# Filler transposes on the tensor queue from the end of the QKV phase into the first attention step

A Trainium2 kernel in raw Bass, reviewed for correctness before it was run.

## The reference

~~~python
import numpy as np
import jax
import jax.numpy as jnp
def _softmax(x, axis=-1):
    return jax.nn.softmax(x, axis=axis)
def _gelu(x):
    return jax.nn.gelu(x, approximate=True)
def _silu(x):
    return jax.nn.silu(x)
def _sigmoid(x):
    return jax.nn.sigmoid(x)
def _layernorm(x, axis=-1, eps=1e-05):
    m = jnp.mean(x, axis=axis, keepdims=True)
    v = jnp.var(x, axis=axis, keepdims=True)
    return (x - m) / jnp.sqrt(v + eps)
def _scatter_add(tgt, idx, src, axis=0):
    return tgt.at[idx].add(src)
def _segment_sum(src, seg, n):
    return jax.ops.segment_sum(src, seg, n)
kernel_name = 'mk_cond_seq_d1_seqx_r2_b22e02'
def setup_inputs(seed: int=0):
    np.random.seed(seed)
    _w = jnp.asarray
    def _rec_inputs():
        import jax
        import jax.numpy as jnp
        _rk = jax.random.key(seed)
        x = 1.648e-05 + 1 * jax.random.normal(jax.random.fold_in(_rk, 1), (2, 2048, 576), jnp.float32)
        _lenS = 2048 - jax.random.randint(jax.random.fold_in(_rk, 7), (2,), 0, max(1, 2048 // 4) + 1, jnp.int32)
        _lenS2 = 2048 - jax.random.randint(jax.random.fold_in(_rk, 8), (2,), 0, max(1, 2048 // 4) + 1, jnp.int32)
        cond_1152 = 0.00914911 + 1.00357 * jax.random.normal(jax.random.fold_in(_rk, 11), (2, 576), jnp.float32)
        return (x, cond_1152)
    x, cond_1152 = _rec_inputs()
    def _L0_cond_setup():
        import jax, jax.numpy as jnp
        import numpy as np
        B, L, C = (8, 512, 576)
        H = 16
        D = C // H
        FF = int(C * 4.0)
        EPS = 1e-06
        def _layernorm(x):
            mu = jnp.mean(x, axis=-1, keepdims=True)
            var = jnp.mean(jnp.square(x - mu), axis=-1, keepdims=True)
            return (x - mu) * jax.lax.rsqrt(var + EPS)
        def _modulate(x, shift, scale):
            return x * (1.0 + scale) + shift
        def _attention(h, W_qkv, b_qkv, W_proj, b_proj):
            b, l, c = h.shape
            qkv = h @ W_qkv + b_qkv
            qkv = qkv.reshape(b, l, 3, H, D)
            q, k, v = (qkv[:, :, 0], qkv[:, :, 1], qkv[:, :, 2])
            scale = D ** (-0.5)
            scores = jnp.einsum('blhd,bmhd->bhlm', q * scale, k)
            attn = jax.nn.softmax(scores, axis=-1)
            o = jnp.einsum('bhlm,bmhd->blhd', attn, v).reshape(b, l, c)
            return o @ W_proj + b_proj
        key = jax.random.key(seed)
        ks = jax.random.split(key, 12)
        s = 0.02
        return {'x': jax.random.normal(ks[0], (B, L, C), jnp.float32), 'c': jax.random.normal(ks[1], (B, 1, C), jnp.float32), 'W_qkv': jax.random.normal(ks[2], (C, 3 * C), jnp.float32) * s, 'b_qkv': jnp.zeros((3 * C,), jnp.float32), 'W_proj': jax.random.normal(ks[3], (C, C), jnp.float32) * s, 'b_proj': jnp.zeros((C,), jnp.float32), 'W_fc1': jax.random.normal(ks[4], (C, FF), jnp.float32) * s, 'b_fc1': jnp.zeros((FF,), jnp.float32), 'W_fc2': jax.random.normal(ks[5], (FF, C), jnp.float32) * s, 'b_fc2': jnp.zeros((C,), jnp.float32), 'W_ada': jax.random.normal(ks[6], (C, 6 * C), jnp.float32) * s, 'b_ada': jnp.zeros((6 * C,), jnp.float32)}
    _L0_cond_all = _L0_cond_setup()
    _L0_cond_in = {k: v for k, v in _L0_cond_all.items() if k in ('W_qkv', 'b_qkv', 'W_proj', 'b_proj', 'W_fc1', 'b_fc1', 'W_fc2', 'b_fc2', 'W_ada', 'b_ada')}
    del _L0_cond_all
    return {'x': x, 'cond_1152': cond_1152, 'L0_cond_W_qkv': _L0_cond_in['W_qkv'], 'L0_cond_b_qkv': _L0_cond_in['b_qkv'], 'L0_cond_W_proj': _L0_cond_in['W_proj'], 'L0_cond_b_proj': _L0_cond_in['b_proj'], 'L0_cond_W_fc1': _L0_cond_in['W_fc1'], 'L0_cond_b_fc1': _L0_cond_in['b_fc1'], 'L0_cond_W_fc2': _L0_cond_in['W_fc2'], 'L0_cond_b_fc2': _L0_cond_in['b_fc2'], 'L0_cond_W_ada': _L0_cond_in['W_ada'], 'L0_cond_b_ada': _L0_cond_in['b_ada']}
def reference(x, cond_1152, L0_cond_W_qkv, L0_cond_b_qkv, L0_cond_W_proj, L0_cond_b_proj, L0_cond_W_fc1, L0_cond_b_fc1, L0_cond_W_fc2, L0_cond_b_fc2, L0_cond_W_ada, L0_cond_b_ada):
    import jax
    import jax.numpy as jnp
    def _L0_cond_ref(x, c, W_qkv, b_qkv, W_proj, b_proj, W_fc1, b_fc1, W_fc2, b_fc2, W_ada, b_ada):
        import jax, jax.numpy as jnp
        import numpy as np
        B, L, C = (8, 512, 576)
        H = 16
        D = C // H
        FF = int(C * 4.0)
        EPS = 1e-06
        def _layernorm(x):
            mu = jnp.mean(x, axis=-1, keepdims=True)
            var = jnp.mean(jnp.square(x - mu), axis=-1, keepdims=True)
            return (x - mu) * jax.lax.rsqrt(var + EPS)
        def _modulate(x, shift, scale):
            return x * (1.0 + scale) + shift
        def _attention(h, W_qkv, b_qkv, W_proj, b_proj):
            b, l, c = h.shape
            qkv = h @ W_qkv + b_qkv
            qkv = qkv.reshape(b, l, 3, H, D)
            q, k, v = (qkv[:, :, 0], qkv[:, :, 1], qkv[:, :, 2])
            scale = D ** (-0.5)
            scores = jnp.einsum('blhd,bmhd->bhlm', q * scale, k)
            attn = jax.nn.softmax(scores, axis=-1)
            o = jnp.einsum('bhlm,bmhd->blhd', attn, v).reshape(b, l, c)
            return o @ W_proj + b_proj
        ada = jax.nn.silu(c) @ W_ada + b_ada
        shift_msa, scale_msa, gate_msa, shift_mlp, scale_mlp, gate_mlp = jnp.split(ada, 6, axis=-1)
        h = _modulate(_layernorm(x), shift_msa, scale_msa)
        x = x + gate_msa * _attention(h, W_qkv, b_qkv, W_proj, b_proj)
        h = _modulate(_layernorm(x), shift_mlp, scale_mlp)
        mlp = jax.nn.gelu(h @ W_fc1 + b_fc1, approximate=True) @ W_fc2 + b_fc2
        x = x + gate_mlp * mlp
        return x
    x = _L0_cond_ref(x, cond_1152[:, None, :], L0_cond_W_qkv, L0_cond_b_qkv, L0_cond_W_proj, L0_cond_b_proj, L0_cond_W_fc1, L0_cond_b_fc1, L0_cond_W_fc2, L0_cond_b_fc2, L0_cond_W_ada, L0_cond_b_ada)
    return x
_drawn_inputs = setup_inputs
def setup_inputs(seed=0):
    import zlib
    import numpy as np
    out = dict(_drawn_inputs(seed))
    spreads = {'L0_cond_b_qkv': (0.0, 0.61),
     'L0_cond_b_proj': (0.0, 0.1),
     'L0_cond_b_fc1': (0.0, 0.426),
     'L0_cond_b_fc2': (0.0, 0.271),
     'L0_cond_b_ada': (0.0, 0.1)}
    factors = {}
    for name, (base, spread) in spreads.items():
        noise = np.random.default_rng([zlib.crc32(name.encode()), seed]).standard_normal(out[name].shape)
        drawn = base * np.exp(spread * noise) if base else spread * noise
        out[name] = jnp.asarray(drawn.astype(out[name].dtype))
    for name, factor in factors.items():
        out[name] = (out[name] * factor).astype(out[name].dtype)
    return out
~~~

## The kernel before

This version passed the check below.

Parts that the change does not touch are left out, as marked.

~~~python
from contextlib import ExitStack
import numpy as np
import concourse.bass as bass
from concourse import mybir
F = mybir.dt.float32
R = mybir.dt.float32r
ALU = mybir.AluOpType
ACT = mybir.ActivationFunctionType
AX = mybir.AxisListType
B = 2
L = 2048
C = 576
H = 16
D = 36
FF = 2304
T = B * L
EPS = 1e-6
SCALE = float(D) ** -0.5
CH = 512
NCH = T // CH
HCH = NCH // 2
KT = 5
NF = 2 * C // 128
HALF = C // 2
VW = D + 1
NH = B * H
LK = L // 2
ROWS = 46
UQ = 8
# ... lines 30 to 43 left out
class Scope:
    def __init__(self, nc, ctx, tag, top, side="left"):
        self.nc, self.ctx, self.tag, self.top, self.side = nc, ctx, tag, top, side
    def sb(self, name, shape, dt=F):
        return self.ctx.enter_context(self.nc.sbuf_tensor(f"{self.tag}_{name}", shape, dt, side=self.side))
    def ps(self, name, shape):
        return self.ctx.enter_context(self.nc.psum_tensor(f"{self.tag}_{name}", shape, F))
    def sem(self, name):
        return self.top.enter_context(self.nc.semaphore(f"{self.tag}_s_{name}"))
# ... lines 53 to 200 left out
class Ahead:
    def __init__(self, S, hh, hl, b1, new, kf):
# ... lines 203 to 207 left out
        G = FF // 6
# ... lines 209 to 253 left out
def program(nc, x, cond, W_qkv, b_qkv, W_proj, b_proj, W_fc1, b_fc1, W_fc2, b_fc2, W_ada, b_ada, out):
    xf = x.rearrange("b l c -> (b l) c")
    of = out.rearrange("b l c -> (b l) c")
    def dram(name, shape):
        return nc.dram_tensor(name, shape, F, kind="Internal").ap()
# ... lines 259 to 271 left out
    with ExitStack() as top:
        P = Scope(nc, top, "g", top)
        ident = P.sb("ident", [128, 128])
        adaT = P.sb("adaT", [128, 6, KT, 2])
        eps = P.sb("eps", [128, 1])
        bq = P.sb("bq", [128, NF])
        sc = P.sb("sc", [128, KT, 2])
        with ExitStack() as late:
            with ExitStack() as both:
                Q = Scope(nc, both, "q", top)
# ... lines 282 to 290 left out
                with ExitStack() as ctx:
                    tile = phase_qkv(nc, Scope(nc, ctx, "a", top), ident, adaT, eps, bq, sc, qs0, ks0, qb0, hh0, lo0,
                                     mx, gd, xf, cond, W_ada, b_ada, W_qkv, b_qkv, qkh, qkl, vd)
                E = Scope(nc, late, "e", top, "right")
# ... lines 295 to 297 left out
                with ExitStack() as ctx:
                    U = Scope(nc, ctx, "w", top)
                    stg, gt, w1 = [U.sb(f"stg{i}", [128, C]) for i in range(2)], U.sb("gt", [128, 2, C]), GatedWeights(U, 1)
                Z = Scope(nc, both, "z", top)
# ... lines 302 to 304 left out
                with ExitStack() as last:
                    W = Prefetch(Scope(nc, last, "w", top), stg, gt, [w0, w1], ah0, al0)
                    with ExitStack() as ctx:
                        rest = phase_attention(nc, Scope(nc, ctx, "b", top), W, tile, ident, qs0, ks0, qb0, k1, mx,
                                               gd, md, W_proj, b_proj, xf, qkh, qkl, vd, ot, sm, rm)
                    N = Ahead(Scope(nc, late, "n", top, "right"), [hh0, ah0], [lo0, al0],
                              mx[:, :, :].rearrange("p q k -> p (q k)")[:, 0:FF // 128], new, kf)
                    with ExitStack() as ctx:
                        phase_proj(nc, Scope(nc, ctx, "c", top), W, rest, first, N, ident, ks0, adaT, eps, xf, ot, sm, rm,
                                   W_fc1, b_fc1, hth, htl, hw, y1)
                with ExitStack() as ctx:
                    phase_mlp(nc, Scope(nc, ctx, "d", top), first, N, gd, hth, htl, hw, y1, y2, of, W_fc1, b_fc1, W_fc2,
                              b_fc2)
def phase_qkv(nc, A, ident, adaT, eps, bq, sc, qs0, ks0, qb0, hh0, lo0, mx, gd, xf, cond, W_ada,
              b_ada, W_qkv, b_qkv, qkh, qkl, vd):
    VS = (2, 3, 4, 5)
    UN = NF + 8
# ... lines 322 to 357 left out
    s_x, s_wq, s_wv = A.sems("x", 2), A.sems("wq", KT), A.sems("wv", KT)
    s_cond, s_ident, s_cz = A.sem("cond"), A.sem("ident"), A.sem("cz")
    s_ct, s_sc, s_am0, s_row0 = A.sem("ct"), A.sem("sc"), A.sem("am0"), A.sem("row0")
    s_vhi, s_vlo, s_qhi, s_qlo = A.sem("vhi"), A.sem("vlo"), A.sem("qhi"), A.sem("qlo")
# ... lines 362 to 374 left out
    V, QK = slice(2 * C, 3 * C), slice(0, 2 * C)
# ... lines 376 to 527 left out
    def tensor(e):
        def prepare(c, n):
# ... lines 530 to 536 left out
            for t in range(4):
                ins = e.transpose(pt[i % 2][:, t * 128:t * 128 + 128], xn[:, t, kt * 128:kt * 128 + 128], ident[:, :])
            ins.then_inc(s_tp, 1)
        def modulation(vi, p):
# ... lines 541 to 543 left out
                if vi == 1:
                    e.wait_ge(s_row, 3)
                elif vi > 1:
                    e.wait_ge(s_ad, vi - 1)
                for kt in range(KT):
                    n = 128 if kt < 4 else 64
                    for j in range(2):
                        ins = e.matmul(sp[j][64 * j:64 * j + 2, 0:HALF], sc[0:n, kt, :],
                                       wa[0:n, kt, j * HALF:(j + 1) * HALF], start=kt == 0, stop=kt == KT - 1)
                ins.then_inc(s_am, 1)
            elif p == 9 and v in (3, 4):
                e.wait_ge(s_row, 3 * vi + 3)
                for kt in range(KT):
                    ins = e.transpose(sp[0][:, kt * 2:kt * 2 + 2], row[:, kt * 128:kt * 128 + 128], ident[0:2, 0:2])
                ins.then_inc(s_tr, 1)
        def score_max(n):
            qb, k = n // 2, n % 2
            if n == 0:
                e.wait_ge(s_row, 12)
                e.wait_ge(s_q0, 128)
                e.wait_ge(s_hf, KT * NCH)
            queries, keys = slice(qb * 128, qb * 128 + 128), slice(k * 512, k * 512 + 512)
            for a in range(2):
                r = slice(64 * a, 64 * a + D)
                if n > 1:
                    e.wait_ge(s_mx, 2 * n - 3 + a)
                e.matmul((pt if n % 2 else sp)[a][:, :], qs0[r, queries], ks0[r, keys], start=True, stop=True).then_inc(s_s, 1)
        def max_rows():
            e.wait_ge(s_nm, 1)
            e.wait_ge(s_mx, 4 * UQ)
            e.transpose(sp[0][0:4, 0:128], nm[:, :], ident[:, :]).then_inc(s_mt, 1)
        def product(c, u, pairs, out):
            n = c * UN + u
            if n:
                e.wait_ge(s_lo, KT * (c + 1))
            if n >= 4:
                evacuated(e, n - 4)
            for k, (w, a) in enumerate(pairs):
                if n == 8 and k % 3 == 0:
                    e.wait_ge(s_qhi, k // 3 + 1)
                    e.wait_ge(s_qlo, k // 3 + 1)
                ins = e.matmul(out, w, a, start=k == 0, stop=k == 13)
            ins.then_inc(s_mm, 1)
        def first_products():
            pairs = [passes_t(wh, wl, wm, wr, hh[0], lo[0], slice(2 * C + u % 2 * HALF, 2 * C + (u % 2 + 1) * HALF),
                              slice(u // 2 * 128, u // 2 * 128 + 128)) for u in range(4)]
            for kt in range(KT):
                if kt == 0:
                    idle(8)
                e.wait_ge(s_hh, kt + 1)
                e.wait_ge(s_vhi, kt + 1)
                e.wait_ge(s_vlo, kt + 1)
                if kt == 4:
                    e.wait_ge(s_lo, KT)
                for u in range(4):
                    for k in (3 * kt, 3 * kt + 1):
                        w, a = pairs[u][k]
                        ins = e.matmul(pm[u][:, 0:HALF], w, a, start=k == 0, stop=k == 13)
                    if kt == KT - 1:
                        ins.then_inc(s_mm, 1)
                if kt < 3:
                    prepare(0, 7 + kt)
                if kt < 4:
                    e.wait_ge(s_lo, kt + 1)
                    for u in range(4):
                        w, a = pairs[u][3 * kt + 2]
                        e.matmul(pm[u][:, 0:HALF], w, a, start=False, stop=False)
        def idle(n):
            for _ in range(n):
                e.transpose(sp[1][:, 0:128], ident[:, :], ident[:, :])
        def first_modulation():
            for kt in range(KT):
                if kt == 1:
                    idle(12)
                n = 128 if kt < 4 else 65
                e.wait_ge(s_wq[kt], 16 if kt < 4 else 32)
                for j in (0, 2, 1, 3):
                    r = 64 * (j // 2)
                    ins = e.matmul(pm[j][r:r + 2, 0:HALF], sc[0:n, kt, :], wa0[kt][0:n, j * HALF:(j + 1) * HALF],
                                   start=kt == 0, stop=kt == KT - 1)
            ins.then_inc(s_am0, 1)
        def turn_modulation():
            e.wait_ge(s_row0, 7)
            for kt in range(KT):
                ins = e.transpose(sp[0][:, kt * 66:kt * 66 + 66], row0[:, kt * 128:kt * 128 + 128], ident[0:66, 0:66])
            ins.then_inc(s_am0, 1)
        e.wait_ge(s_ident, 2)
        idle(8)
        e.wait_ge(s_cond, 16)
        for kt in range(KT):
            ins = e.transpose(cT[:, kt, :], row[:, kt * 128:kt * 128 + 128], ident[0:2, 0:2])
        ins.then_inc(s_ct, 1)
        idle(8)
        e.wait_ge(s_sc, 5)
        first_modulation()
        e.wait_ge(s_ident, 3)
        for n in range(7):
            prepare(0, n)
        turn_modulation()
        for c in range(NCH):
            h, l = hh[c % 2], lo[c % 2]
            for k, (kind, n) in enumerate(steps(c)):
                if kind == "qk":
                    vi, p = mod_step(c, n)
                    if vi is not None:
                        modulation(vi, p)
                for m in maxima(c, kind, n):
                    score_max(m)
                if (c, kind, n) == (NCH - 1, "qk", 5):
                    max_rows()
                if (c, kind, n) == (0, "v", 0):
                    first_products()
                elif (c, kind, n) == (0, "v", 1):
                    pass
                elif kind == "qk":
                    product(c, 8 + n, passes(wh, wl, wm, wr, h, l, slice(n * 128, n * 128 + 128), slice(0, CH)),
                            pm[(c * UN + 8 + n) % 4][:, :])
                else:
                    for n2 in range(2):
                        u = 2 * n + n2
                        product(c, u, passes_t(wh, wl, wm, wr, h, l, slice(2 * C + n2 * HALF, 2 * C + (n2 + 1) * HALF),
                                               slice(n * 128, n * 128 + 128)), pm[(c * UN + u) % 4][:, 0:HALF])
                if c + 1 < NCH:
                    for p in step(c, k):
                        prepare(c + 1, p)
    def vector(e):
        def prepare(c, n):
            i = c % 2
            if n < 2:
                e.wait_ge(s_x[i], 16 * (c // 2 + 1))
                if c:
                    e.wait_ge(s_tp, KT * c)
                for t in range(2 * n, 2 * n + 2):
                    for g in range(2):
                        e.bn_stats(st[:, t, g, :], xin[i][:, t, g * HALF:(g + 1) * HALF]).then_inc(s_bn, 1)
            if n == 1:
                for t in range(4):
                    e.wait_ge(s_bn, 8 * c + 2 * t + 2)
                    e.bn_aggr(mv[:, t, :], st[:, t, :, :]).then_inc(s_st, 1)
                e.wait_ge(s_sd, c + 1)
                e.reciprocal(rs[:, :], sd[:, :]).then_inc(s_rs, 1)
            elif n in (2, 3):
                e.wait_ge(s_rs, c + 1)
                for t in range(2 * n - 4, 2 * n - 2):
                    for a, z, d in ((0, C, 0), (512, C, C)):
                        ins = e.tensor_scalar(xn[:, t, d:d + z - a], xin[i][:, t, a:z], mv[:, t, 0:1], rs[:, t:t + 1],
                                              ALU.subtract, ALU.mult)
                if n == 3:
                    ins.then_inc(s_xn, 1)
            elif 5 <= n < 10:
                kt = n - 5
                k = c * KT + kt
                j = k % 2
                e.wait_ge(s_hf, k + 1)
                if c > 1:
                    e.wait_ge(s_mm, UN * (c - 1))
                if k > 2:
                    e.tensor_copy(hh[i][:, kt, :], hf[j][:, :]).then_inc(s_hh, 1)
                e.wait_ge(s_hh, k + 1)
                if kt < 4:
                    e.tensor_tensor(lo[i][:, kt, :], hf[j][:, :], hh[i][:, kt, :].bitcast(F), ALU.subtract).then_inc(
                        s_lo, 1)
                else:
                    e.tensor_tensor(hh[i][64:128, kt, :], hf[j][64:128, :], hh[i][64:128, kt, :].bitcast(F),
                                    ALU.subtract).then_inc(s_lo, 1)
        def modulation(vi, p):
            v = VS[vi]
            if p == 3:
                e.wait_ge(s_am, vi + 1)
                e.wait_ge(s_bad, 32 * (vi + 1))
                if vi == 1:
                    e.wait_ge(s_gd, 16)
                elif vi > 1:
                    e.wait_ge(s_tr, vi - 1)
                for j in range(2):
                    e.tensor_tensor(row[:, j * HALF:(j + 1) * HALF], sp[j][64 * j:64 * j + 2, 0:HALF],
                                    bad[:, j * HALF:(j + 1) * HALF], ALU.add).then_inc(s_row, 1)
                e.wait_ge(s_row, 3 * vi + 2)
                e.tensor_copy(row[:, C:640], row[:, 512:C]).then_inc(s_row, 1)
            elif p == 9 and v in (3, 4):
                e.wait_ge(s_tr, vi)
                e.tensor_scalar(adaT[:, v, :, :].rearrange("p k b -> p (k b)"), sp[0][:, 0:10],
                                1.0 if v == 4 else 0.0, None, ALU.add).then_inc(s_ad, 1)
        def first_modulation():
            e.wait_ge(s_am0, 1)
            e.wait_ge(s_row0, 1)
            for j in range(2):
                e.tensor_copy(row0[0:2, j * HALF:(j + 1) * HALF], pm[j][0:2, 0:HALF]).then_inc(s_row0, 1)
            e.tensor_copy(row0[0:2, C:640], pm[1][0:2, HALF - 64:HALF]).then_inc(s_row0, 1)
            e.wait_ge(s_am0, 2)
            turned = sp[0][:, 0:66 * KT].rearrange("p (k r) -> p k r", r=66)
            for v in range(2):
                e.tensor_scalar(adaT[:, v, :, :], turned[:, :, 64 * v:64 * v + 2], 1.0 if v else 0.0, None,
                                ALU.add).then_inc(s_row0, 1)
        e.memset(row[:, C:640], 0.0).then_inc(s_cz, 1)
        e.memset(eps[:, :], EPS).then_inc(s_cz, 1)
        e.memset(row0[:, :], 0.0).then_inc(s_row0, 1)
        e.wait_ge(s_sc, 1)
        e.tensor_scalar(e1[:, :, :], ex[:, :, :], 1.0, None, ALU.add).then_inc(s_sc, 1)
        e.wait_ge(s_sc, 2)
        e.reciprocal(rc[:, :, :], e1[:, :, :]).then_inc(s_sc, 1)
        e.wait_ge(s_sc, 3)
        e.wait_ge(s_ct, 1)
        e.tensor_tensor(sc[:, :, :], cT[:, :, :], rc[:, :, :], ALU.mult).then_inc(s_sc, 1)
        e.wait_ge(s_sc, 4)
        e.memset(sc[64:65, 4, :], 1.0).then_inc(s_sc, 1)
        for n in range(5):
            prepare(0, n)
        first_modulation()
        for kt in range(KT):
            low(e, kt, V, sv, s_vhi, s_vlo)
            prepare(0, 5 + kt)
        for c in range(NCH):
            for k, (kind, n) in enumerate(steps(c)):
                if kind == "qk":
                    vi, p = mod_step(c, n)
                    if vi is not None:
                        modulation(vi, p)
                for m in maxima(c, kind, n):
                    for a in range(2):
                        e.wait_ge(s_s, 2 * m + a + 1)
                        k4 = m % 2 * 2 + a
                        e.tensor_reduce(mx[:, m // 2, k4:k4 + 1], (pt if m % 2 else sp)[a][:, :], AX.X, ALU.max).then_inc(
                            s_mx, 1)
                if (c, kind, n) == (NCH - 1, "qk", 4):
                    e.wait_ge(s_mx, 4 * UQ)
                    e.tensor_reduce(nm[:, :], mx[:, 0:4, :], AX.X, ALU.max, negate=True).then_inc(s_nm, 1)
                elif (c, kind, n) == (NCH - 1, "qk", 6):
                    e.wait_ge(s_mt, 1)
                    e.tensor_copy(mh[:, :], sp[0][0:4, 0:128]).then_inc(s_mh, 1)
                    e.wait_ge(s_mh, 1)
                    e.tensor_tensor(ml[:, :], sp[0][0:4, 0:128], mh[:, :].bitcast(F), ALU.subtract).then_inc(s_mh, 1)
                if kind == "qk" and not last(c, kind, n):
                    ft, j = c * NF + n, n % 2
                    e.wait_ge(s_tf, ft + 1)
                    e.tensor_tensor(tl[j][:, :], tf[j][:, :], th[j][:, :].bitcast(F), ALU.subtract).then_inc(s_tl, 1)
                elif kind == "v":
                    for n2 in range(2):
                        u = 2 * n + n2
                        e.wait_ge(s_mm, c * UN + u + 1)
                        if n2 == 0:
                            if c == 0 and n == 0:
                                e.wait_ge(s_bv, 32)
                            if n == 0 and c > 1:
                                e.wait_ge(s_vo[c % 2], 16 * (c // 2))
                        e.tensor_tensor(vx[c % 2][:, n2 * H // 2:(n2 + 1) * H // 2, n, 0:D],
                                        pm[(c * UN + u) % 4][:, 0:HALF].rearrange("p (h d) -> p h d", d=D),
                                        bv[:, n2 * HALF:(n2 + 1) * HALF].rearrange("p (h d) -> p h d", d=D),
                                        ALU.add).then_inc(s_vc, 1)
                    if c == 0:
                        for kt in range(n if n < 2 else n + 1, n + 2 if n else 1):
# ... lines 795 to 851 left out
    def gpsimd(e):
        def ones(i):
            e.memset(vx[i][:, :, :, D:D + 1].rearrange("p h t o -> p (h t) o"), 1.0).then_inc(s_on, 1)
        e.memset(ident[:, :], 0.0).then_inc(s_ident, 1)
        e.wait_ge(s_ident, 1)
        e.affine_select(out=ident[:, :], in_=ident[:, :], compare_op=ALU.not_equal, fill=1.0, base=0,
                        pattern=[[-1, 128]], channel_multiplier=1).then_inc(s_ident, 1)
        e.wait_ge(s_ident, 2)
# ... lines 860 to 875 left out
def phase_attention(nc, A, W, tile, ident, qs0, ks0, qb0, k1, mx, gd, md, W_proj, b_proj, xf, qkh, qkl, vd,
                    ot, sm, rm):
    NB = 2
    NP = 8
    G = NH * 32
    NHB = G // 2
    NBLK = G // 8
    W0 = 24
    LAST = NHB // 2 - 8
    THERE = 2 * UQ
# ... lines 886 to 909 left out
    todo = THERE
    for hb in range(NHB + 1):
        s = Step()
        s.hb, s.last = hb, None
        s.b = hb // 2 if hb % 2 == 0 else None
        s.late = plan[-1].last if plan else 1
        s.units, s.scores = [], []
        for kind in ("mx", "st", "st", "mx"):
            if kind == "st" and hb < NHB:
                x = 4 * hb + 2 * len(s.scores)
                s.scores.append((x, use("st", x), use("st", x + 1)))
            elif kind == "mx" and todo < 32 * NH:
# ... lines 922 to 926 left out
        s.ready = s.b - LAST - 1 if s.b is not None and LAST < s.b <= LAST + KT else None
        s.now = hb - 1 if hb else None
        s.block = (hb - 5) // 4 if hb > 4 and hb % 4 == 1 else None
        s.sums = (hb - 7) // 4 if hb > 6 and hb % 4 == 3 else None
        s.summed = (hb - 11) // 4 if hb > 10 and hb % 4 == 3 else None
        s.inverse = (hb - 12) // 4 if hb > 11 and hb % 4 == 0 else None
        s.inverted = (hb - 14) // 4 if hb > 13 and hb % 4 == 2 else None
        s.divide = (hb - 16) // 4 if hb > 15 and hb % 4 == 0 else None
        s.over = (hb - 17) // 4 if hb > 16 and hb % 4 == 1 else None
        plan.append(s)
    def bank(k):
# ... lines 938 to 948 left out
        if h:
            e.wait_ge(sem, 128 * h)
    def rows_there(e, p):
        h, u = divmod(p, 4)
        if p:
            e.wait_ge(s_m[h % NB], 64 * (4 * (h // NB) + u + (h % NB)))
    def weight(b):
        j, r = divmod(b - W0, 4) if b is not None else (-1, 0)
        return divmod(j, KT) if 0 <= j < 2 * KT and r == 0 else (None, None)
    def before(s, n):
        return None if s.b is None else s.b - n
    def sync(e):
        def load(h, rows, q, k, sem):
            i, b, hd = h % NB, h // H, h % H
            if h == 1:
                e.wait_ge(s_one, 1)
            else:
                e.wait_ge(s_st, 64 * (h - 1))
            if h == H:
                tile.stored(e)
            loaded(e, h - 1, sem)
            for dst, r, src, f0, n, t, w in rows(q[i], k[i], qkh, qkl, hd * D, C + hd * D, b * L):
                e.dma_start(dst[r:r + n, :].bitcast(F), src[f0:f0 + n, t:t + w]).then_inc(sem, 16)
        def load_v(h):
            if h > 1:
                e.wait_ge(s_pv, 32 * (h - 1))
            e.dma_start(vs[h % 2][:, :, :].rearrange("p k d -> p (k d)"), vd[h, :, :]).then_inc(s_v[h % 2], 16)
        def max_rows(p):
            h, u = divmod(p, 4)
            for j, m in enumerate((mh, ml)):
                e.wait_ge(s_mh, 2 * p - 1 + j)
                e.dma_start(md[j, :, :], m[:, :].bitcast(F)).then_inc(s_md, 16)
            e.wait_ge(s_md, 32 * p)
            for j in range(2):
                for r in (ROWS - 2 + j, 64 + ROWS - 2 + j):
                    e.dma_start(qb[h % NB][r:r + 1, u * 512:u * 512 + 512].bitcast(F),
                                md[j, :, :].rearrange("(b c) t -> c b t", b=4)[0:4, :, :]).then_inc(s_m[h % NB], 16)
        load_v(0)
        for b in range(2):
            e.dma_start(W.gt[:, b, :], gd[0, b, :].partition_broadcast(128)).then_inc(W.s_bc, 16)
            e.dma_start(W.gb[:, b, :], b_proj.partition_broadcast(128)).then_inc(W.s_bc, 16)
        tile.store(e, qkh, qkl)
        for s in plan:
            i, kt = weight(s.b)
            if i is not None:
                if i == 1 and kt < 2:
                    e.wait_ge(W.w[0].lo, KT)
                W.w[i].load(e, kt, W.stg, W_proj)
            if s.late is not None:
                max_rows(s.late)
            if s.inverse is not None:
                W.inverse_out(e, s.inverse, rm)
            if s.hb < NHB:
                h, r = divmod(s.hb, 16)
                if r == 0 and h + 1 < NH:
                    load(h + 1, rows_a, qa, ka, s_qa)
                if r == 8 and h + 1 < NH:
                    load(h + 1, rows_b, qb, kb, s_qb)
                if r == 4 and h + 1 < NH:
                    load_v(h + 1)
            if s.over is not None:
                W.store(e, s.over, ot)
            if s.block is not None:
                W.sums_out(e, s.block, sm)
            if s.sums is not None:
                W.sums_in(e, s.sums, sm)
            if s.inverted is not None:
                W.inverse_in(e, s.inverted, rm)
            if s.b == LAST - 2:
                for i in range(2):
                    e.wait_ge(s_o[i], 16 * NBLK // 4)
                W.load_tokens(e, 0, W.oi, ot)
            elif s.b == LAST + 1:
                W.load_x(e, 0, W.x1, xf)
        e.wait_ge(s_qa, 128 * (NH - 1))
        e.wait_ge(s_qb, 128 * (NH - 1))
        for i in range(NB):
            e.wait_ge(s_m[i], 64 * (4 * NH // NB - 1 + i))
        for i in range(2):
            e.wait_ge(s_v[i], 16 * NH // 2)
        e.wait_ge(W.s_a[0], 48)
        e.wait_ge(W.s_x[0], 16)
        e.wait_ge(W.s_bc, 64)
        e.wait_ge(W.s_sr, 16 * (NBLK - 1))
        e.wait_ge(W.s_rb, 16 * (NBLK - 3))
        for w in W.w:
            w.loaded(e)
    def tensor(e):
        def score_max(n, *slots):
            h, k = divmod(n, 32)
            q, c, i = k // 2, k % 2, h % NB
            queries, keys = slice(q * 128, q * 128 + 128), slice(c * 512, c * 512 + 512)
            if k == 0:
                loaded(e, h, s_qa)
            for a in range(2):
                r = slice(64 * a, 64 * a + D)
                bank_free(e, slots[a])
                e.matmul(bank(slots[a])[:, :], qa[i][r, queries], ka[i][r, keys], start=True, stop=True).then_inc(s_s, 1)
        def scores_t(x, *slots):
            h, p, j = x // 64, x // 16, x % 16 // 2
            i = h % NB
            if j == 0:
                loaded(e, h, s_qb)
                rows_there(e, p)
            keys, queries = slice(j * 128, j * 128 + 128), slice(p % 4 * 512, p % 4 * 512 + 512)
            for a in range(2):
                r = slice(64 * a, 64 * a + 64)
                bank_free(e, slots[a])
                e.matmul(bank(slots[a])[:, :], ka[i][r, keys], qa[i][r, queries], start=True, stop=False)
            for a in range(2):
                r = slice(64 * a, 64 * a + ROWS)
                e.matmul(bank(slots[a])[:, :], kb[i][r, keys], qb[i][r, queries], start=False, stop=True).then_inc(s_st, 1)
        def products(g):
            h, blk, j = g // 32, g // 8, g % 8
            if g % 32 == 0:
                e.wait_ge(s_v[h % 2], 16 * (h // 2 + 1))
            if g == 0:
                e.wait_ge(tile.s_tf, NCH * NF)
            elif j == 0:
                e.wait_ge(s_oa, 2 * blk)
            e.wait_ge(s_p, 2 * g + 2)
            for a in range(2):
                ins = e.matmul(op[64 * a:64 * a + VW, :], vs[h % 2][:, j + 8 * a, :],
                               pt[g % NP][:, a * 512:a * 512 + 512], start=j == 0, stop=j == 7)
            ins.then_inc(s_pv, 1)
        for s in plan:
            for u in s.units[0:1]:
                score_max(*u)
            for x in s.scores:
                scores_t(*x)
            for u in s.units[1:2]:
                score_max(*u)
            if s.now is not None:
                products(2 * s.now)
                products(2 * s.now + 1)
    def vector(e):
        def score_max(n, *slots):
            p, k = n // UQ, n % 32
            if p > 4:
                e.wait_ge(s_nm, p - 3)
            m, c = 2 * (n - THERE), k % 2
            for a in (0, 1) if c else (1, 0):
                src = bank(slots[a])[:, :]
                if c or a:
                    e.wait_ge(s_s, m + a + 1)
                else:
                    e.wait_ge(s_cp, m // 4 + 1)
                    src = early[:, :]
                col = 2 * c + a
                e.tensor_reduce(mx[:, k // 2, col:col + 1], src, AX.X, ALU.max).then_inc(s_mx, 1)
        def row_max(p):
            e.wait_ge(s_nm, p)
            if p > 1:
                e.wait_ge(s_mx, 2 * (UQ * (p + 1) - THERE))
                e.wait_ge(s_mt, p - 1)
            q = p % 4 * 4
            e.tensor_reduce(nm[:, 0:4], mx[:, q:q + 4, :], AX.X, ALU.max, negate=True).then_inc(s_nm, 1)
            e.wait_ge(s_nm, p + 1)
            if p > 1:
                e.wait_ge(s_mh, 2 * p - 2)
            e.transpose(nt[:, :], nm[:, :]).then_inc(s_mt, 1)
            e.wait_ge(s_mt, p)
            rows_there(e, p - 1)
            e.tensor_copy(mh[:, :], nt[:, :]).then_inc(s_mh, 1)
            e.wait_ge(s_mh, 2 * p - 1)
            e.tensor_tensor(ml[:, :], nt[:, :], mh[:, :].bitcast(F), ALU.subtract).then_inc(s_mh, 1)
        e.memset(nm[:, :], 0.0).then_inc(s_nm, 1)
        row_max(1)
        for s in plan:
            if s.block is not None:
                i = s.block % 2
                e.wait_ge(s_pv, 8 * (s.block + 1))
                if s.block > 1:
                    e.wait_ge(s_oc, s.block - 1)
                e.tensor_copy(oa[i][:, :], op[64:64 + VW, :]).then_inc(s_oa, 1)
                e.tensor_copy(ob[i][:, :], op[0:VW, :]).then_inc(s_oa, 1)
            if s.hb == 0:
                tile.low(e)
            for u in s.units:
                score_max(*u)
                if u[0] % UQ == UQ - 1:
                    row_max(u[0] // UQ)
            if s.summed is not None:
                W.invert(e, s.summed)
    def scalar(e):
        def first_out(n, slot, _):
            m = 2 * (n - THERE)
            e.wait_ge(s_s, m + 1)
            if m:
                e.wait_ge(s_mx, m - 2)
            e.activation(early[:, :], bank(slot)[:, :], ACT.Copy).then_inc(s_cp, 1)
        def exps(x, k):
            g, a = divmod(x, 2)
            e.wait_ge(s_st, x + 1)
            if g >= NP and a == 0:
                e.wait_ge(s_pv, g - NP + 1)
            e.activation(pt[g % NP][:, a * 512:a * 512 + 512], bank(k)[:, :], ACT.Exp, scale=SCALE).then_inc(s_p, 1)
        for s in plan:
            if s.hb == 0:
                tile.evict(e)
            for u in s.units[0:1]:
                first_out(*u)
            for x, *slots in s.scores:
                for a in range(2):
                    exps(x + a, slots[a])
            i, kt = weight(before(s, 2))
            if i is not None:
                W.w[i].high(e, kt, W.stg)
            kt = plan[s.hb - 1].ready if s.hb else None
            if kt is not None:
                e.wait_ge(W.s_a[0], 48)
                e.activation(W.ah[:, kt, :], W.oi[:, kt, :], ACT.Copy).then_inc(W.s_ah, 1)
    def gpsimd(e):
        def low(kt):
            e.wait_ge(W.s_ah, kt + 1)
            if kt == 0:
                e.wait_ge(s_st, 64 * (NH - 1))
            if kt < 4:
                e.tensor_tensor(W.al[:, kt, :], W.oi[:, kt, :], W.ah[:, kt, :].bitcast(F), ALU.subtract).then_inc(
                    W.s_al, 1)
            else:
                e.wait_ge(W.s_al, kt)
                e.wait_ge(W.s_xg, 4)
                e.tensor_tensor(W.ah[64:128, kt, :], W.oi[64:128, kt, :], W.ah[64:128, kt, :].bitcast(F),
                                ALU.subtract).then_inc(W.s_al, 1)
                e.wait_ge(W.s_al, KT)
        def bias(t):
            e.wait_ge(W.s_x[0], 16)
            e.tensor_tensor(W.x1[:, t, :], W.x1[:, t, :], W.gb[:, 0, :], ALU.add).then_inc(W.s_xg, 1)
        e.memset(kb[1].bitcast(F), 1.0).then_inc(s_one, 1)
        e.wait_ge(s_one, 1)
        for w in W.w:
            w.zero(e)
        e.wait_ge(W.s_bc, 64)
        for b in range(2):
            e.tensor_tensor(W.gb[:, b, :], W.gb[:, b, :], W.gt[:, b, :], ALU.mult).then_inc(W.s_gb, 1)
        e.wait_ge(W.s_gb, 2)
        for s in plan:
            if s.divide is not None:
                W.divide(e, s.divide)
            if s.block is not None:
                i = s.block % 2
                e.wait_ge(s_oa, 2 * s.block + 2)
                if s.block > 3:
                    e.wait_ge(s_o[i], 16 * (s.block // 2 - 1))
                e.tensor_tensor(oc[s.block % 4][:, :], oa[i][:, :], ob[i][:, :], ALU.add).then_inc(s_oc, 1)
            i, kt = weight(before(s, 1))
            if i is not None:
                W.w[i].gate(e, kt, W.stg, W.gt)
            i, kt = weight(before(s, 2))
            if i is not None:
                W.w[i].low(e, kt, W.stg)
            if s.b is not None and LAST + 2 <= s.b < LAST + 2 + KT:
                kt = s.b - LAST - 2
                if kt < 4:
                    bias(kt)
                low(kt)
    with nc.Block() as block:
# ... lines 1207 to 1212 left out
def phase_proj(nc, A, W, rest, first, N, ident, ks0, adaT, eps, xf, ot, sm, rm, W_fc1, b_fc1, hth, htl, hw,
# ... lines 1214 to 1216 left out
    NR = 9
# ... lines 1218 to 1234 left out
    SPARE = NCH - 1
# ... lines 1236 to 1382 left out
    def tensor(e):
        for kind, c, n in work():
            i, k = c % 2, c * KT + n
            if kind == "back":
                e.wait_ge(s_xn, 4 * (c + 1))
                turned_free(e, kind, k)
                for t in range(4):
                    ins = e.transpose(pt[place[kind, k] % 4][:, t * 128:t * 128 + 128],
                                      xn[:, t, n * 128:n * 128 + 128], ident[:, :])
                ins.then_inc(s_tb, 1)
            elif kind == "fc1":
# ... lines 1394 to 1573 left out
def phase_mlp(nc, A, first, N, gd, hth, htl, hw, y1, y2, of, W_fc1, b_fc1, W_fc2, b_fc2):
    NT = FF // 2 // 128
    FH = FF // 2
    G3 = FH // 3
    NN = 2 * NCH
# ... lines 1579 to 1598 left out
    ORDER = [0, NCH - 1] + list(range(1, NCH - 1))
    s_af, s_ah, s_al, s_f2, s_ug, s_y = (A.sem("af"), A.sem("ah"), A.sem("al"), A.sem("f2"),
                                               A.sem("ug"), A.sem("y"))
    DONE = 5
# ... lines 1603 to 1631 left out
    GROUP = 6
# ... lines 1633 to 1637 left out
    WHOLE = [n for n in range(2, NN) if ORDER[n % NCH] not in (0, NCH - 1)]
# ... lines 1639 to 1884 left out
_INS = ["x", "cond_1152", "L0_cond_W_qkv", "L0_cond_b_qkv", "L0_cond_W_proj", "L0_cond_b_proj", "L0_cond_W_fc1",
        "L0_cond_b_fc1", "L0_cond_W_fc2", "L0_cond_b_fc2", "L0_cond_W_ada", "L0_cond_b_ada"]
def kernel(**inputs):
# ... lines 1888 to 1891 left out
    for name in _INS:
        a = np.ascontiguousarray(inputs[name])
        arrays[f"in_{name}"] = a
        args.append(nc.dram_tensor(f"in_{name}", a.shape, mybir.dt.from_np(a.dtype), kind="ExternalInput").ap())
    args.append(nc.dram_tensor("out_0", (B, L, C), F, kind="ExternalOutput").ap())
# ... lines 1897 to 1900 left out
~~~

## The change

The tensor engine goes quiet between the last QKV product and the first attention products, and its clock falls back when it is idle. The change adds dummy transposes of `ident` to keep the array busy across that gap. Ten go to `sp[1]` at the end of `phase_qkv`. Three and four go to `op` in the first attention step, before the first real product writes it. Their results are never read.

~~~diff
--- before.py
+++ after.py
@@ -665,8 +665,9 @@
                                                slice(n * 128, n * 128 + 128)), pm[(c * UN + u) % 4][:, 0:HALF])
                 if c + 1 < NCH:
                     for p in step(c, k):
                         prepare(c + 1, p)
+        idle(10)
     def vector(e):
         def prepare(c, n):
             i = c % 2
             if n < 2:
@@ -1070,15 +1071,22 @@
             for a in range(2):
                 ins = e.matmul(op[64 * a:64 * a + VW, :], vs[h % 2][:, j + 8 * a, :],
                                pt[g % NP][:, a * 512:a * 512 + 512], start=j == 0, stop=j == 7)
             ins.then_inc(s_pv, 1)
+        def idle(n):
+            for _ in range(n):
+                e.transpose(op[:, 0:128], ident[:, :], ident[:, :])
         for s in plan:
             for u in s.units[0:1]:
                 score_max(*u)
             for x in s.scores:
                 scores_t(*x)
+            if s.hb == 0:
+                idle(3)
             for u in s.units[1:2]:
                 score_max(*u)
+            if s.hb == 0:
+                idle(4)
             if s.now is not None:
                 products(2 * s.now)
                 products(2 * s.now + 1)
     def vector(e):
~~~

## The check

The check is the build for the chip, then a run in the instruction-level simulator with its race detector on. The run must end, and the outputs must be finite and agree with the reference within bounds. The ways it can end:

A. it passes
B. a data race: two accesses to the same memory (SBUF, PSUM or DRAM) that nothing orders, a PSUM bank conflict among them
C. a semaphore race: a wait that different increments can meet, or an increment or clear that is not ordered with a wait and can change what the wait sees
D. deadlock or hang: instructions wait on each other for ever, whether the build finds the cycle, the simulator stops, or the run times out
E. NaN or inf turns up in an output or on the way
F. wrong values: finite, but they differ from the reference by more than the check allows
G. a read of memory that was never written or still holds another tile's data, or an access out of bounds
H. the build refuses the kernel: no space, an operand or instruction that the hardware rules do not allow, or a check of the builder such as low-precision accumulation
I. the chip stops the program with an error

## The review, before the run

The motive matches the Trainium skill's "TensorE: Matmul & The Clock Gate": the array runs at half rate after an idle window. A filler transpose is still a real PSUM write, so each target bank needs its pending readers found.

**`idle(10)` into `sp[1]`, end of `phase_qkv`.**
- Vector reads `sp[1]` for the modulation sums and for even-numbered maxima.
- Modulation is closed by `e.wait_ge(s_row, 12)` in `score_max(0)`: four vectors, three increments each.
- There are 16 maxima units with two reduces each, so `s_mx` ends at 32. The last `sp` unit is m = 14, whose reduces bring `s_mx` to 30.
- `score_max(15)` waits only for 28, but `max_rows` then waits `s_mx, 4 * UQ` = 32 at ("qk", 5), before the new call.
- The later `mh` and `ml` reads use `sp[0]`. A 512-column fp32 tile fills a bank, so `sp[0]` is a separate bank. Safe.

**Operands and later accumulation.**
- `ident` lives in the top scope, was written long before, and is passed to `phase_attention`. The form `e.transpose(x[:, 0:128], ident, ident)` is already in use.
- `op` holds rows 64 to 100 and 512 columns, so a 128 by 128 output should fit.
- The first real product uses `start=j == 0`, so leftover identity data and written-bits do not enter the sum.
- No semaphore is incremented, so no count moves and no new wait can hang.

**`idle(3)` and `idle(4)` into `op`, step `hb == 0`.** This place deserves the least trust.
- `phase_qkv` does not evacuate its final QK tile. Vector skips it with `not last(c, kind, n)`, and the returned `tile` finishes it in the next phase: scalar runs `tile.evict(e)`, vector `tile.low(e)`, sync `tile.store`.
- That last product has index 7·17 + 8 + 8 = 135, and 135 % 4 = 3, so the tile sits in `pm[3]` when attention starts.
- The old code guards the first write of `op`: `if g == 0: e.wait_ge(tile.s_tf, NCH * NF)`, that is 72, the count after the last eviction.
- The tensor engine writes only PSUM, and `op` is the only output of `products`. The guard therefore makes sense only if `op` occupies the bank that still holds this tile. The allocation lines are hidden, but no other purpose fits. `pt` is written by scalar after `evict` in its own queue and is covered by `s_p`.
- The new transposes precede `products(0)`, which first runs at `hb == 1`, so they bypass that wait.

**Does an earlier wait cover `idle(3)`?**
- The first maxima unit is n = 16, so k = 16 and the `k == 0` load wait is skipped.
- `scores_t(0)` calls `loaded(e, 0, s_qb)` and `rows_there(e, 0)`. Both are no-ops because `h` and `p` are zero.
- Up to here one maxima unit and two score pairs take 2 + 2 + 2 = 6 slots. With `op` in one bank there should be seven score banks, so `bank_free` has no earlier use to wait on.
- Tensor therefore reaches `idle(3)` without having waited on anything scalar does in this phase. Scalar's eviction may still be reading columns 0:128 of the bank.

The second maxima unit would reuse the first slot. Waiting for it to be freed probably orders `idle(4)` behind scalar's `first_out`, and so behind `evict`. That does nothing for `idle(3)`.

**Consequence.** Tensor's write and scalar's read touch the same bank with no ordering edge. Ten matmuls run first, so the read probably finishes in time and the values may be right, but this rests on timing alone. The Trainium skill's "PSUM — Partial Sum Buffer" says a tensor write against a ScalarE read of one bank and quadrant is a collision. If the write landed first, identity values would replace part of the last K tile. The race detector should report the pair. Waiting on `tile.s_tf` before the filler, or aiming it at a bank with no pending reader, would close it.

Chances: A 12%, B 80%, C 1%, D 1%, E 1%, F 3%, G 1%, H 1%, I 0%.

Forecast: B.

## The result

The version failed with a data race.

~~~text
PsumBankConflict: PSUM bank conflict (core 0): Activation READ(a_pm3) and the earlier PE WRITE(b_op) both use PSUM bank 3, partitions 0-31, and nothing orders them: the earlier instruction is PE instruction #2236 and engine Activation is only synchronized with PE instructions through #2223. Two engines may not access one 2048-byte PSUM bank within the same 32-partition quadrant at the same time, reads included and whether or not their bytes overlap (here partitions 0-127 on PE and 0-127 on Activation): the bank is one single-ported RAM per partition and the hardware does not arbitrate. On trn2 the NEFF runs to completion and NRT reports TRAINIUM_NC_ERROR_TYPE_PSUM_COLLISION (NRT_EXEC_COMPLETED_WITH_ERR, code 1004), a colliding read can return corrupted data and a colliding Activation or DVE write is mostly dropped; measured for every pairing of a PE write, an Activation read or write and a DVE read or write in one block, clean across quadrants and across banks. Order the two with a semaphore wait, or put them on different banks. (neuron-cc's scheduler fences such pairs, in a pass concourse does not run; Tile serializes the accesses to each PSUM bank.)
Prior Instruction I-7622 :  PE Matmult out=[dt.float32@b_op_set:[[512, 128], [1, 128]]] in=[dt.float32@g_ident_set:[[128, 128], [1, 128]], dt.float32@g_ident_set:[[128, 128], [1, 128]]] start_tensor_calc=True stop_tensor_calc=True is_transpose=True tile_size=(128, 128) tile_position=(0, 0) 
Current Instruction I-28728 : ACT Activation wait:S[a_s_qo0]>=1248 out=[dt.float32@a_tf_set:[[1024, 128], [1, 512]]] in=[dt.float32@a_pm3_set:[[512, 128], [1, 512]], dt.float32@g_bq_set+8:[[9, 128], [1, 1]], 1, 0] func=ActivationFunctionType.Identity 
~~~

## The repair

A later version passed the same check. Against the failing version:

~~~diff
--- before.py
+++ after.py
@@ -1068,30 +1068,28 @@
             elif j == 0:
                 e.wait_ge(s_oa, 2 * blk)
             e.wait_ge(s_p, 2 * g + 2)
             for a in range(2):
                 ins = e.matmul(op[64 * a:64 * a + VW, :], vs[h % 2][:, j + 8 * a, :],
                                pt[g % NP][:, a * 512:a * 512 + 512], start=j == 0, stop=j == 7)
             ins.then_inc(s_pv, 1)
         def idle(n):
             for _ in range(n):
-                e.transpose(op[:, 0:128], ident[:, :], ident[:, :])
+                e.transpose(ring[6][:, 0:128], ident[:, :], ident[:, :])
         for s in plan:
             for u in s.units[0:1]:
                 score_max(*u)
             for x in s.scores:
                 scores_t(*x)
             if s.hb == 0:
-                idle(3)
+                idle(6)
             for u in s.units[1:2]:
                 score_max(*u)
-            if s.hb == 0:
-                idle(4)
             if s.now is not None:
                 products(2 * s.now)
                 products(2 * s.now + 1)
     def vector(e):
         def score_max(n, *slots):
             p, k = n // UQ, n % 32
             if p > 4:
                 e.wait_ge(s_nm, p - 3)
             m, c = 2 * (n - THERE), k % 2
~~~

## Which parts matter

Each of these was run through the same check:

- only the part of the repair at lines 1077 to 1077 (from `e.transpose(op[:, 0:128], ident[:, :], ident[:, :])`) of the failing version: failed with a data race ("PsumBankConflict: PSUM bank conflict (core 0): DVE READ(b_st6) and the earlier PE WRITE(b_st6) both use PSUM bank 7, partitions 0-31, and nothing orders them: the earlier instruction is PE instruction #2242 and engine DVE is only synchronized with PE instructions through #2237. Two engines may not access one 2048-byte PSUM bank within the same 32-partition quadrant at the same time, reads included and whether or not their bytes overlap (here partitions 0-127 on PE and 0-127 on DVE): the bank is one single-ported RAM per partition and the hardware does no")
- only the part of the repair at lines 1084 to 1088 (from `idle(3)`) of the failing version: failed with a data race, as before

## Why

**The fault.** The new `idle` in `phase_attention` writes `op`: `e.transpose(op[:, 0:128], ident[:, :], ident[:, :])`. The tool puts `b_op` and `a_pm3` in the same PSUM bank, bank 3. When attention starts, that bank still holds a finished result that nobody has read.

The pending result is the last QK tile of `phase_qkv`. The last product has index 7·17 + 8 + 8 = 135, and 135 % 4 = 3, so it went to `pm[3]`. The reported read agrees: its source is `a_pm3` and its bias operand is `g_bq_set+8`, feature tile 8 of `NF` = 9. Scalar performs this read at `hb == 0` through `tile.evict(e)`, carrying `wait:S[a_s_qo0]>=1248`. The counter's producer is in lines left out.

Before the change, the first write of `op` was in `products(0)`, behind `e.wait_ge(tile.s_tf, NCH * NF)`. `products` first runs at `hb == 1`. The transposes run at `hb == 0` and do not pass that wait.

**The instruction numbers.** They can be counted if #2223, through which Activation is synchronized, is the last tensor instruction of `phase_qkv` and waits take no number. Step 0 then issues two matmuls for the first maxima unit and four for each of two `scores_t` calls, #2224 to #2233. `idle(3)` is #2234 to #2236, and #2236 is the reported write.

Continuing, the second maxima unit is #2237 and #2238, and `idle(4)` is #2239 to #2242. The numbers in the partial run's message match this too.

In the tool's order the write is the earlier of the two. So this is more than a shared-bank objection: columns 0:128 of the unread tile would already have been overwritten by the transposed identity.

**The repair.** Two edits are needed together, as the runs of parts show.

- Only the target changed to `ring[6]`: the conflict on bank 3 is no longer what is reported. `idle(4)` now writes `b_st6` (bank 7) after the second maxima unit has put scores there. Vector is synchronized through #2237, the matmul that produced those scores, while #2242 overwrites them unordered.
- Only `idle(6)` in place of the two calls, target still `op`: failed as before, because the filler still writes bank 3 ahead of the eviction.

Together, the filler writes `ring[6]` only before the second maxima unit first uses it. The next writer of that bank is a `start=True` score matmul in the same queue, and vector waits on `s_s` from that matmul. Bank 3 is again first written behind `tile.s_tf`. This cures the fault; it does not hide it.

Raising the count from 3 to 6 appears to be about filler length only; a repair keeping `idle(3)` was not run. The `idle(10)` in `phase_qkv` is untouched by the repair, and the repaired version passes with it.

**Not settled.** `bank_free` and the slot assignment are left out, so whether `idle(4)` into `op` was also unordered against the eviction is unknown. Keeping `op` and waiting on `tile.s_tf` before the filler was not run; it would also make the tensor queue wait for the eviction.

## On a chip

Yes, it can do harm: the Trainium skill's "PSUM — Partial Sum Buffer" says a tensor write that meets a ScalarE read in one bank and quadrant raises a collision error and can return wrong data to the read. Even without overlap in time, the code lets the identity overwrite 128 columns of the last K tile before they are read. Whether either happens in a given run depends on timing that nothing shown measures.

## The review in hindsight

The forecast was right. The deciding step was asking why an existing wait was there: "The guard therefore makes sense only if `op` occupies the bank that still holds this tile." Together with 135 % 4 = 3, this named both sides of the conflict though the allocation lines are left out. The walk through `scores_t(0)` and the slot count for `bank_free`, whose code is left out, then argued that no earlier wait covered `idle(3)`. The tool's number fits that call.

One judgement was too mild: "Ten matmuls run first, so the read probably finishes in time". It assumed that scalar's eviction starts promptly. The tool's order has the write first, with the eviction carrying a wait on `a_s_qo0`. The eviction code is left out, so the wait could not be read, and the code in view could not settle the estimate.

Of its two remedies, moving the filler to a bank with no pending reader is the one the repair took. The review did not warn that a score bank free at `idle(3)` can hold live scores by `idle(4)`, after the second maxima unit. The run of the target change alone shows that this matters.

## What to carry to other kernels

Filler work on the tensor engine is a real PSUM write, so for each call find the last reader of the target's physical bank, including readers carried over from an earlier phase under another tensor name. When a new write is placed ahead of the first guarded use of a buffer, look at that guard: the new write does not pass it, so check whether some earlier wait orders the new write behind the same event. A target that is free at one point of a step can hold live data a few instructions later, so check every call site of a shared filler helper separately.
